# A change to a kernel

A Trainium2 kernel in Tile for eight cores. Each change is traced through the code before it is run; then its result is given, and at the end why.

## The inputs

From the reference program:

~~~python
kernel_name = 'mk_rec_standalone_d1_rec_r8_704400'
_drawn_inputs = setup_float32
def setup_float32(seed: int=0):
    np.random.seed(seed)
    _w = jnp.asarray
    def _rec_inputs():
        import jax
        import jax.numpy as jnp
        _rk = jax.random.key(0)
        r_inputs = -0.00103678 + 1.00048 * jax.random.normal(jax.random.fold_in(_rk, 1), (512, 40, 16), jnp.float32)
        return r_inputs
    r_inputs = _rec_inputs()
    def _L0_rec_setup():
        import jax, jax.numpy as jnp
        import numpy as np
        B, M, D = (256, 40, 16)
        UNITS = [100, 100, 100]
        W_SCALE = 0.05
        key = jax.random.key(0)
        ks = jax.random.split(key, 6)
        inputs = jax.random.normal(ks[0], (B, M, D), dtype=jnp.float32)
        W0 = jax.random.normal(ks[1], (M, M, UNITS[0]), dtype=jnp.float32) * W_SCALE
        W1 = jax.random.normal(ks[2], (M, UNITS[0], UNITS[1]), dtype=jnp.float32) * W_SCALE
        W2 = jax.random.normal(ks[3], (M, UNITS[1], UNITS[2]), dtype=jnp.float32) * W_SCALE
        b0 = jnp.zeros((UNITS[0],), dtype=jnp.float32)
        b1 = jnp.zeros((UNITS[1],), dtype=jnp.float32)
        b2 = jnp.zeros((UNITS[2],), dtype=jnp.float32)
        lin_w = jax.random.normal(ks[4], (sum(UNITS), 1), dtype=jnp.float32) * W_SCALE
        lin_b = jnp.zeros((1,), dtype=jnp.float32)
        return {'inputs': inputs, 'W0': W0, 'W1': W1, 'W2': W2, 'b0': b0, 'b1': b1, 'b2': b2, 'lin_w': lin_w, 'lin_b': lin_b}
    _L0_rec_all = _L0_rec_setup()
    _L0_rec_in = {k: v for k, v in _L0_rec_all.items() if k in ('W0', 'W1', 'W2', 'b0', 'b1', 'b2', 'lin_w', 'lin_b')}
    del _L0_rec_all
    return {'r_inputs': r_inputs, 'L0_rec_W0': _L0_rec_in['W0'], 'L0_rec_W1': _L0_rec_in['W1'], 'L0_rec_W2': _L0_rec_in['W2'], 'L0_rec_b0': _L0_rec_in['b0'], 'L0_rec_b1': _L0_rec_in['b1'], 'L0_rec_b2': _L0_rec_in['b2'], 'L0_rec_lin_w': _L0_rec_in['lin_w'], 'L0_rec_lin_b': _L0_rec_in['lin_b']}
def setup_float32(seed=0):
    import zlib
    import numpy as np
    out = dict(_drawn_inputs(seed))
    spreads = {'L0_rec_b0': (0.0, 0.1), 'L0_rec_b1': (0.0, 0.292), 'L0_rec_b2': (0.0, 0.294)}
    factors = {}
    for name, (base, spread) in spreads.items():
        noise = np.random.default_rng([zlib.crc32(name.encode()), seed]).standard_normal(out[name].shape)
        drawn = base * np.exp(spread * noise) if base else spread * noise
        out[name] = jnp.asarray(drawn.astype(out[name].dtype))
    for name, factor in factors.items():
        out[name] = (out[name] * factor).astype(out[name].dtype)
    return out
def setup_inputs():
    return {k: jnp.asarray(v).astype(jnp.bfloat16) for k, v in setup_float32(0).items()}
~~~

## The kernel

This version passes the check below.

~~~python
import numpy as np
import concourse.bass as bass
import concourse.tile as tile
from concourse import mybir
BF16 = mybir.dt.bfloat16
F32 = mybir.dt.float32
MULT = mybir.AluOpType.mult
ADD = mybir.AluOpType.add
COPY = mybir.ActivationFunctionType.Copy
ENG = mybir.EngineType
M = 40
D = 16
H = 100
JP = 16
JL = 13
NC = 8
BK = 5
CH = 8
GR = 24
ROWS = BK * GR
KD = 60
WIN = M + 1
NT = 1024
NG = NC * JL
LC = BK
XROW = 128 - ROWS
KG = [128 if c < LC else ROWS + (c == LC) for c in range(CH)]
KC = [ROWS + (c == LC) for c in range(CH)]
C_ID, C_SEL = KD, KD + H
SPREAD = 4
C_REP = C_SEL + SPREAD * 128
C_END = C_REP + 128
COPIED = (5, 6, 7, 4)
TWO_ONES = 1.0019378662109375
QC, KC0 = 320, 324
NSEL = M + 1
def input_shard_spec():
    every = ("core_a", "core_b", "hbm")
    return {"r_inputs": (every, None, None), "L0_rec_W2": (every, None, None)}
def _const_table():
    t = np.zeros((H, C_END), np.float32)
    for p in range(H):
        for m in range(KD):
            t[p, m] = float(m % M == p % M)
    for k in range(BK):
        for i in range(GR):
            t[(CH * k + i) % M, C_REP + k * GR + i] = 0.5 if i < CH else 1.0
            for c in range(SPREAD):
                t[CH * k + c, C_SEL + c * 128 + k * GR + i] = 1.0
    for i in range(XROW):
        t[M, C_REP + ROWS + i] = 1.0
        for c in range(SPREAD):
            t[LC * i + c, C_SEL + c * 128 + ROWS + i] = 1.0
    t[:H, C_ID:C_SEL] = np.eye(H)
    return t
def _fold_table():
    f = np.zeros((128, 8), np.float32)
    for p in range(128):
        f[p, p // D] = 1.0
    return f
def kernel(tc, ins, outs):
    nc = tc.nc
    x, w0, w1, w2 = ins["r_inputs"], ins["L0_rec_W0"], ins["L0_rec_W1"], ins["L0_rec_W2"]
    b0, b1, b2 = ins["L0_rec_b0"], ins["L0_rec_b1"], ins["L0_rec_b2"]
    lw, lb = ins["L0_rec_lin_w"], ins["L0_rec_lin_b"]
    out = outs[0]
    const_d = nc.inline_tensor(_const_table().astype(mybir.dt.np(BF16)), name="const_c")
    fold_d = nc.inline_tensor(_fold_table(), name="fold_c")
    with tc.sbuf_pool(name="sb", bufs=1) as sb, tc.psum_pool(name="ps", bufs=1) as ps:
        def bank(name):
            return ps.tile([128, 512], F32, name=name, tag="A", bufs=4)
        def pair(name):
            return ps.tile([128, NT], F32, name=name, tag="B", bufs=2)
        vT = sb.tile([M, H], BF16, name="vT")
        row = sb.tile([1, 64], BF16, name="row")
        rows = sb.tile([1, NC, 64], BF16, name="rows")
        w2t = sb.tile([H, 5, H], BF16, name="w2t")
        l2b = sb.tile([H, H], BF16, name="l2b")
        con = sb.tile([128, C_END], BF16, name="con")
        w1t = sb.tile([M, JL, H], BF16, name="w1t")
        xt = sb.tile([128, NT], BF16, name="xt")
        xp = sb.tile([128, NT], BF16, name="xp")
        P = sb.tile([128, CH, NT], BF16, name="P")
        wall = sb.tile([128, NC, H], BF16, name="wall")
        w0n = sb.tile([M, 5, H], BF16, name="w0n")
        w0t = sb.tile([M, 5, H], BF16, name="w0t")
        s0 = sb.tile([M, 5, H], BF16, name="s0")
        gall = sb.tile([128, NC, CH, JP], BF16, name="gall")
        slin = sb.tile([M, JP], BF16, name="slin")
        s2 = sb.tile([KD, WIN, JP], BF16, name="s2")
        v2 = sb.tile([H, 1 + KD], BF16, name="v2")
        cs = sb.tile([128, 8, NG], F32, name="cs")
        R = sb.tile([128, 8], F32, name="R")
        vec = sb.tile([H, 2], BF16, name="vec")
        bt = sb.tile([H, 2], BF16, name="bt")
        lbt = sb.tile([1, 1], BF16, name="lbt")
        fold = sb.tile([128, 8], F32, name="fold")
        with tc.collective(
            replica_groups=[list(range(NC))],
            shared_outs=[vT[:], wall[0:ROWS], gall[0:ROWS], gall[ROWS:128, :, 0:LC, :], rows[:]], sems=4,
        ) as cc, tc.manual_schedule(engines={ENG.PE, ENG.DVE, ENG.Activation, ENG.Pool, ENG.SP}):
            sem_v, sem_w, sem_g, sem_o = cc.sems
            dummy = sb.tile([128, 512], BF16, name="dummy")
            warm = sb.tile([1, 1], F32, name="warm")
            nc.vector.memset(dummy[:], 0.0)
            nc.vector.memset(xt[:, 0:512].bitcast(F32), TWO_ONES)
            nc.vector.memset(con[:, C_SEL:C_END], 0.0)
            nc.vector.memset(xt[:, 512:NT].bitcast(F32), TWO_ONES)
            xv = x[:, :, :].rearrange("b i d -> i b d")
            def load_x(h, eng):
                eng.dma_start(
                    out=xt[0:M, h * 512:(h + 1) * 512].rearrange("i (b d) -> i b d", d=D),
                    in_=xv[:, h * 32:(h + 1) * 32, :],
                )
            nc.sync.dma_start(out=w2t[:], in_=w2[:, :, :].rearrange("k h l -> h k l"))
            nc.sync.dma_start(out=l2b[:], in_=lw[200:300, :].rearrange("l o -> o l").to_broadcast([H, H]))
            load_x(0, nc.scalar)
            nc.scalar.activation(out=warm[:], in_=dummy[0:1, 0:1], func=COPY)
            pid = nc.sync.partition_id()
            j0 = (13 * pid - 4 * ((pid + 1) >> 3)).with_bounds(min_val=0, max_val=H - JL)
            nc.sync.dma_start(
                out=w0n[:], in_=w0[:, :, :].rearrange("(k r) a j -> r a k j", r=CH)[pid, :, :, :]
            )
            nc.sync.dma_start(
                out=w0t[:], in_=w0[:, :, :].rearrange("a (k r) j -> a r k j", r=CH)[:, pid, :, :]
            )
            nc.sync.dma_start(out=w1t[:], in_=w1[:, bass.ds(j0, JL), :])
            nc.sync.dma_start(out=fold[:], in_=fold_d[:, :])
            nc.sync.dma_start(out=lbt[:], in_=lb[:].unsqueeze(1))
            nc.sync.dma_start(out=bt[:, 0:1], in_=b1[:].unsqueeze(1))
            nc.scalar.dma_start(out=con[0:NSEL, C_SEL:C_END], in_=const_d[0:NSEL, C_SEL:C_END])
            load_x(1, nc.scalar)
            nc.gpsimd.dma_start(out=con[0:H, 0:C_SEL], in_=const_d[:, 0:C_SEL])
            nc.gpsimd.dma_start(out=vec[:], in_=lw[100:300, :].rearrange("(t h) o -> h (t o)", t=2))
            nc.gpsimd.dma_start(out=wall[ROWS:ROWS + 1, LC, :], in_=b0[:].unsqueeze(0))
            nc.gpsimd.dma_start(
                out=gall[ROWS:ROWS + 1, 0:7, LC, 0:JL], in_=lw[0:7 * JL, :].rearrange("(r j) o -> o r j", j=JL)
            )
            nc.gpsimd.dma_start(out=gall[ROWS:ROWS + 1, 7, LC, 0:JL], in_=lw[H - JL:H, :].rearrange("j o -> o j"))
            nc.gpsimd.dma_start(out=bt[:, 1:2], in_=b2[:].unsqueeze(1))
            copied = {}
            for c in COPIED:
                bs = sb.tile([ROWS, NT], BF16, name="bs", tag="bs", bufs=CH)
                nc.sync.dma_start(out=bs[:], in_=xt[c:M:CH, :].unsqueeze(1).to_broadcast([BK, GR, NT]))
                copied[c] = bs
                if c == COPIED[0]:
                    for k in COPIED:
                        if k < LC:
                            nc.sync.dma_start(out=P[ROWS:128, k, :], in_=xt[k:M:LC, :])
            nc.vector.memset(P[96:128, LC, :].bitcast(F32), TWO_ONES)
            nc.vector.memset(s2[:], 0.0)
            nc.vector.memset(slin[:], 0.0)
            nc.vector.memset(cs[:, :, 7 * JL:7 * JL + 1], 1.0)
            nc.vector.memset(cs[:, :, 7 * JL + 1:7 * JL + 4], 0.0)
            def fill(n):
                wp = bank("wp")
                for _ in range(n):
                    nc.tensor.matmul(wp[:], lhsT=dummy[:, 0:128], rhs=dummy[:], start=True, stop=True)
            fill(7)
            v5 = sb.tile([H, 5], BF16, name="v5")
            with nc.allow_low_precision("V feeds a bf16 matmul"):
                for k in range(5):
                    junk = sb.tile([H, H], BF16, name="vjunk", tag="vjunk", bufs=2)
                    nc.vector.scalar_tensor_tensor(
                        out=junk[:], in0=w2t[:, k, :], scalar=1.0, in1=l2b[:], op0=MULT, op1=MULT,
                        accum_out=v5[:, k:k + 1],
                    )
            wid = con[0:M, 0:KD]
            pieces = dict(copied)
            def spread_half(c, h, dst, lo=C_SEL):
                nc.tensor.matmul(
                    dst, lhsT=con[:, lo + c * 128:lo + (c + 1) * 128], rhs=xt[:, h * 512:(h + 1) * 512],
                    start=True, stop=True,
                )
            def replicate(h):
                xr = bank("xr")
                spread_half(0, h, xr[:], lo=C_REP)
                return xr
            def keep(h, xr):
                nc.scalar.activation(out=xp[:, h * 512:(h + 1) * 512], in_=xr[:], func=COPY)
            def spread(c):
                bp = pair("bp")
                for h in range(2):
                    spread_half(c, h, bp[:, h * 512:(h + 1) * 512])
                pieces[c] = bp
            def evac(c):
                bs = sb.tile([128, NT], BF16, name="bs", tag="bs", bufs=CH)
                nc.scalar.activation(out=bs[:], in_=pieces[c][:], func=COPY)
                pieces[c] = bs
            def mult(c, eng=nc.vector):
                n = pieces[c].shape[0]
                eng.tensor_tensor(out=P[0:n, c, :], in0=pieces[c][:], in1=xp[0:n, :], op=MULT)
            def mult_half(c, h, src, eng=nc.vector):
                n = slice(h * 512, (h + 1) * 512)
                q = src.shape[0]
                eng.tensor_tensor(out=P[0:q, c, n], in0=src, in1=xp[0:q, n], op=MULT)
            w1T = sb.tile([H, JL, KD], BF16, name="w1T")
            def turn_w1(j, n):
                w1p = bank("w1p")
                for o in range(n):
                    nc.tensor.matmul(w1p[0:H, o * KD:(o + 1) * KD], lhsT=w1t[:, j + o, :], rhs=wid, start=True, stop=True)
                dst = w1T[:, j:j + n, :].rearrange("h j k -> h (j k)")
                return dst, w1p[0:H, 0:n * KD]
            keep(0, replicate(0))
            vp = bank("vp")
            nc.tensor.matmul(vp[0:5, 0:H], lhsT=v5[:], rhs=con[0:H, C_ID:C_SEL], start=True, stop=True)
            v5T = sb.tile([5, H], BF16, name="v5T")
            nc.vector.tensor_copy(out=v5T[:], in_=vp[0:5, 0:H])
            inc = cc.remote_dma_broadcast_einops(vT[:], v5T[:], remote_sem=sem_v, repeat="R k h -> S (R k) h")
            zero = bank("zero")
            spread_half(0, 0, zero[:])
            xr1 = replicate(1)
            keep(1, xr1)
            zero_h1 = pair("bp")
            spread_half(0, 1, zero_h1[:, 0:512])
            zero1 = sb.tile([128, 512], BF16, name="zero1")
            nc.scalar.activation(out=zero1[:], in_=zero_h1[:, 0:512], func=COPY)
            one = bank("one")
            spread_half(1, 0, one[:])
            dst, w1p = turn_w1(0, 7)
            nc.scalar.activation(out=dst, in_=w1p, func=COPY)
            w1_rest = turn_w1(7, 6)
            nc.vector.tensor_tensor(out=s0[:], in0=w0n[:], in1=w0t[:], op=ADD)
            inc_w = 0
            for k in range(BK):
                for i, n in ((0, min(GR, M - CH * k)), (M - CH * k, GR - M + CH * k)):
                    if n > 0:
                        a, p = (CH * k + i) % M, GR * k + i
                        inc_w += cc.remote_dma_broadcast_einops(
                            wall[p:p + n], s0[a:a + n, k, :], remote_sem=sem_w, repeat="R a j -> S a R j"
                        )
            nc.vector.tensor_copy(out=v2[:, 0:1], in_=vec[:, 0:1])
            mult_half(0, 0, zero[:])
            mult_half(1, 0, one[:])
            cc.wait_inc(sem_v, inc, acquire=[vT[:]])
            v2p = bank("v2p")
            nc.tensor.matmul(v2p[0:H, 0:KD], lhsT=vT[:], rhs=wid, start=True, stop=True)
            nc.vector.tensor_copy(out=v2[:, 1:1 + KD], in_=v2p[0:H, 0:KD])
            nc.vector.tensor_copy(out=w1_rest[0], in_=w1_rest[1])
            mult_half(0, 1, zero1[:], nc.gpsimd)
            spread(2)
            evac(2)
            one = bank("one")
            spread_half(1, 1, one[:])
            mult_half(1, 1, one[:])
            for bk, (j, n) in enumerate(((0, 7), (7, 6))):
                sp = bank("sp")
                spv = sp[0:KD, 0:n * WIN].rearrange("a (j k) -> a j k", k=WIN)
                for o in range(n):
                    nc.tensor.matmul(
                        spv[:, o, :], lhsT=w1T[:, j + o, :], rhs=v2[:, 0:WIN],
                        start=(o == 0), stop=False, skip_group_check=True,
                    )
                nc.tensor.matmul(
                    spv[:, :, 1:WIN], lhsT=v2[:, 1:1 + KD], rhs=w1T[:, j:j + n, 0:M],
                    start=False, stop=True, skip_group_check=True,
                )
                dst = s2[:, :, j:j + n].rearrange("a k j -> a j k")
                if bk == 0:
                    nc.vector.tensor_copy(out=dst, in_=spv)
                else:
                    for o, lhsT, rhs in (
                        (QC, v2[:, 1:1 + KD], bt[:, 0:1]), (KC0, vec[:, 0:1], bt[:, 0:1]), (KC0, vec[:, 1:2], bt[:, 1:2]),
                    ):
                        nc.tensor.matmul(
                            sp[0:lhsT.shape[1], o:o + 1], lhsT=lhsT, rhs=rhs,
                            start=False, stop=True, skip_group_check=True,
                        )
                    nc.scalar.activation(out=dst, in_=spv, func=COPY)
            spread(3)
            evac(3)
            mult(2)
            mult(6)
            nc.vector.tensor_copy(out=slin[:, 0:JL], in_=s2[0:M, 0, 0:JL])
            nc.vector.tensor_copy(out=slin[:, JL:JL + 1], in_=sp[0:M, QC:QC + 1])
            k0 = sb.tile([1, 1], F32, name="k0")
            nc.vector.scalar_tensor_tensor(
                out=k0[:], in0=sp[0:1, KC0:KC0 + 1], scalar=float(D), in1=lbt[:], op0=MULT, op1=ADD
            )
            mult(5, nc.gpsimd)
            inc_g = 0
            for k in range(BK):
                inc_g += cc.remote_dma_broadcast_einops(
                    gall[GR * k:GR * k + GR].rearrange("a r c j -> a r (c j)"),
                    s2[CH * k:CH * k + GR, 1 + CH * k:1 + CH * k + CH, :].rearrange("a c j -> a (c j)"),
                    remote_sem=sem_g, repeat="R a f -> S a R f",
                )
            inc_g += cc.remote_dma_broadcast_einops(
                gall[ROWS:128, :, 0:LC, :], slin[:].rearrange_multi_partition("(i c) j -> i c j", c=LC),
                remote_sem=sem_g, repeat="R i c j -> S i R c j",
            )
            accC = []
            def layer1(c, first=False, last=False):
                for t in range(8):
                    nc.tensor.matmul(
                        accC[t // 4][:, (t % 4) * H:(t % 4 + 1) * H], lhsT=P[0:KC[c], c, t * 128:(t + 1) * 128],
                        rhs=wall[0:KC[c], c, :], start=(first and t % 4 == 0), stop=last, skip_group_check=True,
                    )
            mult(3)
            mult_half(7, 0, pieces[7][:, 0:512])
            mult_half(7, 1, pieces[7][:, 512:NT], nc.gpsimd)
            cc.wait_inc(sem_w, inc_w, acquire=[wall[0:ROWS]])
            accC += [bank("accC"), bank("accC")]
            layer1(0, first=True)
            layer1(1)
            layer1(2)
            layer1(6)
            for h in range(2):
                mult_half(4, h, pieces[4][:, h * 512:(h + 1) * 512])
            cc.wait_inc(sem_g, inc_g, acquire=[gall[0:ROWS], gall[ROWS:128, :, 0:LC, :]])
            nc.vector.tensor_copy(out=gall[:, 7, 0:LC, 0], in_=gall[:, 7, 0:LC, JL])
            nc.vector.memset(gall[:, 7, LC:CH, 0:1], 0.0)
            layer1(5)
            layer1(3)
            layer1(7)
            layer1(4, last=True)
            for bk in range(2):
                av = accC[bk][:, 0:4 * H].rearrange("p (t j) -> p t j", j=H)
                nc.scalar.activation(out=cs[:, bk * 4:bk * 4 + 4, 0:7 * JL], in_=av[:, :, 0:7 * JL], func=COPY)
                nc.scalar.activation(out=cs[:, bk * 4:bk * 4 + 4, 7 * JL + 4:NG], in_=av[:, :, 7 * JL:H], func=COPY)
            for t in range(8):
                acc = pair("accG") if t < 2 else bank("accG")
                for c in range(CH):
                    nc.tensor.matmul(
                        acc[:, 0:NG], lhsT=P[0:KG[c], c, t * 128:(t + 1) * 128], rhs=gall[0:KG[c], :, c, 0:JL],
                        start=(c == 0), stop=(c == CH - 1),
                    )
                junk = sb.tile([128, NG], F32, name="junk", tag="junk", bufs=2)
                nc.vector.scalar_tensor_tensor(
                    out=junk[:], in0=acc[:, 0:NG], scalar=1.0, in1=cs[:, t, :],
                    op0=MULT, op1=MULT, accum_out=R[:, t:t + 1],
                )
            fin = pair("fin")
            for t in range(8):
                nc.tensor.matmul(fin[0:1, t * 8:(t + 1) * 8], lhsT=R[:, t:t + 1], rhs=fold[:], start=True, stop=True)
            nc.vector.tensor_scalar_add(out=row[:], in0=fin[0:1, 0:64], scalar1=k0[:])
            inc = cc.remote_dma_broadcast_einops(rows[:], row[:], remote_sem=sem_o, repeat="R p f -> S p R f")
            cc.wait_inc(sem_o, inc, acquire=[rows[:]])
        nc.sync.dma_start(out=out[:, :].rearrange("n o -> o n"), in_=rows[:].rearrange("p r f -> p (r f)"))
~~~

## The check

Each version is built for the chip and then run in the instruction-level simulator with its race detector on. The run must end, and the outputs must be finite and agree with the reference within bounds. A version can fail by a data race, a semaphore race, a deadlock, NaN or inf, wrong values, a read of memory that it has not written, or a refusal by the build. The simulator fills memory that was never written with NaN and refuses most reads of bytes that still belong to an earlier tile. Tile gives a tile its slot at its first write; tiles of one tag take their slots in the order in which the code first writes them, while other ready work may be reordered; a deadlock over slots is found when the kernel is built. The race detector takes semaphore waits and drains, with what follows from them, as order. Queue order serves between TensorE's matmuls and transposes, except in the row-tile case below; on another engine it does not order a compute instruction's write after an earlier compute instruction's read, whatever the distance. It also counts as data races, when nothing orders them, two engines on one PSUM bank and 32-partition quadrant, reads included; two matmuls from different row tiles of one tiling mode into one bank and quadrant; and two Pool instructions in which different Q7 cores both read or both write the same 16 partitions, the cores being counted from each operand's start partition. A wait on an engine's compute instruction covers its earlier compute instructions. Most reads of SBUF or PSUM bytes last written under another tensor's name are refused, padding included.

## Change 1, to the kernel above

~~~diff
--- before.py
+++ after.py
@@ -12,6 +12,7 @@
 D = 16
 H = 100
 JP = 16
+VP = 6
 JL = 13
 NC = 8
 BK = 5
@@ -71,7 +72,7 @@
             return ps.tile([128, 512], F32, name=name, tag="A", bufs=4)
         def pair(name):
             return ps.tile([128, NT], F32, name=name, tag="B", bufs=2)
-        vT = sb.tile([M, H], BF16, name="vT")
+        vall = sb.tile([H, NC, VP], BF16, name="vall")
         row = sb.tile([1, 64], BF16, name="row")
         rows = sb.tile([1, NC, 64], BF16, name="rows")
         w2t = sb.tile([H, 5, H], BF16, name="w2t")
@@ -97,14 +98,14 @@
         fold = sb.tile([128, 8], F32, name="fold")
         with tc.collective(
             replica_groups=[list(range(NC))],
-            shared_outs=[vT[:], wall[0:ROWS], gall[0:ROWS], gall[ROWS:128, :, 0:LC, :], rows[:]], sems=4,
+            shared_outs=[vall[:], wall[0:ROWS], gall[0:ROWS], gall[ROWS:128, :, 0:LC, :], rows[:]], sems=4,
         ) as cc, tc.manual_schedule(engines={ENG.PE, ENG.DVE, ENG.Activation, ENG.Pool, ENG.SP}):
             sem_v, sem_w, sem_g, sem_o = cc.sems
             dummy = sb.tile([128, 512], BF16, name="dummy")
             warm = sb.tile([1, 1], F32, name="warm")
-            nc.vector.memset(dummy[:], 0.0)
+            nc.vector.memset(con[:, C_SEL:C_END].bitcast(F32), 0.0)
             nc.vector.memset(xt[:, 0:512].bitcast(F32), TWO_ONES)
-            nc.vector.memset(con[:, C_SEL:C_END], 0.0)
+            nc.vector.memset(dummy[:].bitcast(F32), 0.0)
             nc.vector.memset(xt[:, 512:NT].bitcast(F32), TWO_ONES)
             xv = x[:, :, :].rearrange("b i d -> i b d")
             def load_x(h, eng):
@@ -114,6 +115,7 @@
                 )
             nc.sync.dma_start(out=w2t[:], in_=w2[:, :, :].rearrange("k h l -> h k l"))
             nc.sync.dma_start(out=l2b[:], in_=lw[200:300, :].rearrange("l o -> o l").to_broadcast([H, H]))
+            nc.scalar.dma_start(out=con[0:NSEL, C_SEL:C_END], in_=const_d[0:NSEL, C_SEL:C_END])
             load_x(0, nc.scalar)
             nc.scalar.activation(out=warm[:], in_=dummy[0:1, 0:1], func=COPY)
             pid = nc.sync.partition_id()
@@ -128,7 +130,6 @@
             nc.sync.dma_start(out=fold[:], in_=fold_d[:, :])
             nc.sync.dma_start(out=lbt[:], in_=lb[:].unsqueeze(1))
             nc.sync.dma_start(out=bt[:, 0:1], in_=b1[:].unsqueeze(1))
-            nc.scalar.dma_start(out=con[0:NSEL, C_SEL:C_END], in_=const_d[0:NSEL, C_SEL:C_END])
             load_x(1, nc.scalar)
             nc.gpsimd.dma_start(out=con[0:H, 0:C_SEL], in_=const_d[:, 0:C_SEL])
             nc.gpsimd.dma_start(out=vec[:], in_=lw[100:300, :].rearrange("(t h) o -> h (t o)", t=2))
@@ -157,7 +158,8 @@
                 for _ in range(n):
                     nc.tensor.matmul(wp[:], lhsT=dummy[:, 0:128], rhs=dummy[:], start=True, stop=True)
             fill(7)
-            v5 = sb.tile([H, 5], BF16, name="v5")
+            v5 = sb.tile([H, VP], BF16, name="v5")
+            nc.vector.memset(v5[:, 5:VP], 0.0)
             with nc.allow_low_precision("V feeds a bf16 matmul"):
                 for k in range(5):
                     junk = sb.tile([H, H], BF16, name="vjunk", tag="vjunk", bufs=2)
@@ -166,6 +168,7 @@
                         accum_out=v5[:, k:k + 1],
                     )
             wid = con[0:M, 0:KD]
+            inc = cc.remote_dma_broadcast_einops(vall[:], v5[:], remote_sem=sem_v, repeat="R h k -> S h R k")
             pieces = dict(copied)
             def spread_half(c, h, dst, lo=C_SEL):
                 nc.tensor.matmul(
@@ -202,11 +205,6 @@
                 dst = w1T[:, j:j + n, :].rearrange("h j k -> h (j k)")
                 return dst, w1p[0:H, 0:n * KD]
             keep(0, replicate(0))
-            vp = bank("vp")
-            nc.tensor.matmul(vp[0:5, 0:H], lhsT=v5[:], rhs=con[0:H, C_ID:C_SEL], start=True, stop=True)
-            v5T = sb.tile([5, H], BF16, name="v5T")
-            nc.vector.tensor_copy(out=v5T[:], in_=vp[0:5, 0:H])
-            inc = cc.remote_dma_broadcast_einops(vT[:], v5T[:], remote_sem=sem_v, repeat="R k h -> S (R k) h")
             zero = bank("zero")
             spread_half(0, 0, zero[:])
             xr1 = replicate(1)
@@ -232,10 +230,12 @@
             nc.vector.tensor_copy(out=v2[:, 0:1], in_=vec[:, 0:1])
             mult_half(0, 0, zero[:])
             mult_half(1, 0, one[:])
-            cc.wait_inc(sem_v, inc, acquire=[vT[:]])
-            v2p = bank("v2p")
-            nc.tensor.matmul(v2p[0:H, 0:KD], lhsT=vT[:], rhs=wid, start=True, stop=True)
-            nc.vector.tensor_copy(out=v2[:, 1:1 + KD], in_=v2p[0:H, 0:KD])
+            cc.wait_inc(sem_v, inc, acquire=[vall[:]])
+            for k in range(0, KD, M):
+                n = min(M, KD - k)
+                nc.vector.tensor_copy(
+                    out=v2[:, 1 + k:1 + k + n].rearrange("h (r k) -> h r k", k=5), in_=vall[:, 0:n // 5, 0:5]
+                )
             nc.vector.tensor_copy(out=w1_rest[0], in_=w1_rest[1])
             mult_half(0, 1, zero1[:], nc.gpsimd)
             spread(2)
~~~

### Trace

1. The diff, hunk by hunk.
 - New constant `VP = 6`.
 - `vT` [40, 100] becomes `vall` [100, 8, 6] bf16, 96 bytes per partition.
 - `shared_outs` names `vall[:]` in place of `vT[:]`; there are still four semaphores.
 - The memsets of `con` and `dummy` swap places and become F32 through `bitcast`.
 - The scalar-queue load of `con[0:NSEL, C_SEL:C_END]` moves ahead of `load_x(0, ...)`.
 - `v5` grows to [100, 6], and its column 5 is memset.
 - The broadcast on `sem_v` moves up and sends `v5` directly.
 - `vp`, `v5T` and the transposing matmul go (tag A).
 - `v2p` and its matmul go (tag A); two VectorE copies fill `v2[:, 1:61]` from `vall`.

2. Memset legality. C_SEL = 60 + 100 = 160 and C_END = 160 + 512 + 128 = 800. The slice of `con` has 640 bf16, so 320 F32, starting at byte 320, a multiple of 4; the row is 1600 bytes, also a multiple of 4. `dummy` has 512 bf16, so 256 F32. Zero has the same bits in either type. The Trainium skill's VectorE page says a zero memset may be issued over 4-byte words when the count is whole and the start is a multiple of 4. Both meet that.

3. Does the earlier load of `con` overtake the memset? The load writes rows 0 to 40, bytes 320 to 1599, which `con[:, C_SEL:C_END]` has just zeroed. The memset stands before the load in the code and touches the same tile, so Tile puts a wait on the load. `load_x(0)` depends only on the memset of `xt[:, 0:512]`, and `warm` on `dummy`; all three producers are VectorE memsets that wait for nothing. The ScalarE queue therefore has no cycle. Rows 41 to 127 of the selector keep their zeros for the 128-row `lhsT` in `spread_half`. The Pool load of `con[0:H, 0:C_SEL]` is disjoint in bytes.

4. Does the broadcast read an unwritten part of `v5`? `nc.vector.memset(v5[:, 5:VP], 0.0)` writes column 5 on all 100 partitions. `accum_out=v5[:, k:k + 1]` writes columns 0, 1, 2, 3 and 4. The send `cc.remote_dma_broadcast_einops(vall[:], v5[:], ...)` comes after the loop and reads all six, so it waits for the last accumulation and the memset. The accumulations stay inside `allow_low_precision`. Nothing writes `v5` afterwards, so the send's read has no later writer to race with.

5. Shape of the send. The pattern is `"R h k -> S h R k"`: h = 100, R = 8, k = 6, which matches `vall` [100, 8, 6]. It has the form of `"R a j -> S a R j"` for `wall`, where the partition also stays put and the sender indexes the middle dimension. Sender 0 writes bytes 0 to 11 of each row, sender 3 bytes 36 to 47, sender 7 bytes 84 to 95. The slices are disjoint and together cover all 96 bytes. The short runs fall under the DMA page's remark that transfers below 512 bytes are read-modify-write; it states this as a rate matter, and the semaphore counts landed data.

6. Semaphore count. `inc` is assigned by the moved send and next reassigned only by the final send on `sem_o`. Between them only `inc_w` and `inc_g` change. So `cc.wait_inc(sem_v, inc, acquire=[vall[:]])` takes the right number. `sem_v` has one send per core and one wait, so no second phase can fill the count.

7. Can the moved send stall across cores? Of data it needs only `w2t`, `l2b` and VectorE work that precedes any `wait_inc`. Every core thus issues its send before any core must meet its wait. The engine that issues it is not printed, but the earlier Pool and SP loads need no remote data, and the Pool multiplication `mult_half(0, 1, ...)` comes later.

8. The new copies. `range(0, 60, 40)` gives k = 0 and k = 40. First trip: n = 40, output `v2[:, 1:41]` seen as [100, 8, 5], input `vall[:, 0:8, 0:5]`. Last trip: n = 20, output `v2[:, 41:61]` as [100, 4, 5], input `vall[:, 0:4, 0:5]`. There is no middle trip. Column 1 + m receives m = 5r + k; columns 41 to 60 repeat m = 0 to 19. The removed matmul computed `vT` against `wid`, whose entry is 1 where m % 40 matches p % 40, and `vT` row 5R + k held `v5` column k of sender R. The mapping agrees: column 40 reads sender 7's k = 4, column 60 sender 3's k = 4. The removed transpose and selection multiplied by ones and zeros, so the bf16 values also agree.

9. Legality and order of the copies. Both operands are SBUF, start at partition 0 and are bf16; the output at byte 2 is aligned to its element. The Trainium skill's SBUF page asks for element alignment only. Padding column 5 of `vall` is not read. The acquire covers all of `vall`, so the VectorE readers follow the arrival; the `v2` matmuls then depend on three writers: column 0, columns 1 to 40, columns 41 to 60.

10. Tag A with two tiles removed: four slots. The first writes come in the order wp, xr, zero, xr, one, w1p, w1p, one, sp, sp, accC, accC. Is a slot needed that only a later PE instruction frees? The first `one` can take wp's slot, the first w1p xr0's after `keep(0)`, the second w1p xr1's after `keep(1)`. Even taken strictly in rotation, the second w1p would take zero's slot, released by `mult_half(0, 0, ...)`, which needs `xp` and `zero` and no w1p. The later `one` then takes xr1's slot, the two sp tiles those of the first `one` and first w1p, the accC tiles those of the second w1p and later `one`. All have readers that do not depend on the newcomer. Tag B is unchanged.

11. VectorE now waits for `vall` before copying `w1_rest`. PE meanwhile needs tag-A slots freed by w1p0's ScalarE copy and by `mult_half(0, 0)` and `mult_half(1, 0)`, which precede the wait. No cycle forms. The identity at `C_ID` is still loaded but unused, which is harmless.

12. Weighing. The riskiest new access is the VectorE read of remotely written `vall`; `cc.wait_inc(sem_v, inc, acquire=[vall[:]])` closes it. The remaining doubt is the builder's treatment of 12-byte remote runs, which no printed line refuses. The forecast is a pass.

Verdict before the run: it passes the check (chance of passing: 85 in 100).

### Result

The version passed the check.

## Why change 1 passed

A near version failed with a data race:

~~~text
concourse.bass_interp.WorkerRaceCondition: Worker process crashed during simulation: 1 (exit code 1), 2 (exit code 1), 5 (exit code 1), 6 (exit code 1), 7 (exit code 1)
Worker 1 raised bass_rust.RaceCondition: Multi-core race on v2_100: prior op issued by core 0, current op issued by core 0 (detected on core 0)
WRITE(v2_100) without proper synchronization with prior op WRITE(v2_100) that updates collective_0_88 to 4, but this WRITE only waited on collective_0_88 >= 0.
The two writes touch different bytes of one aligned 4-byte SBUF block, which the hardware read-modify-writes as a unit.
[cut]
~~~

From that version to this one (the hunks that bear on the fault; one other is left out):

~~~diff
--- before.py
+++ after.py
@@ -13,4 +13,5 @@
 H = 100
 JP = 16
+VP = 6
 JL = 13
 NC = 8
@@ -72,5 +73,5 @@
         def pair(name):
             return ps.tile([128, NT], F32, name=name, tag="B", bufs=2)
-        v2 = sb.tile([H, 1 + KD], BF16, name="v2")
+        vall = sb.tile([H, NC, VP], BF16, name="vall")
         row = sb.tile([1, 64], BF16, name="row")
         rows = sb.tile([1, NC, 64], BF16, name="rows")
@@ -97,5 +99,5 @@
         with tc.collective(
             replica_groups=[list(range(NC))],
-            shared_outs=[v2[:, 1:1 + M], wall[0:ROWS], gall[0:ROWS], gall[ROWS:128, :, 0:LC, :], rows[:]], sems=4,
+            shared_outs=[vall[:], wall[0:ROWS], gall[0:ROWS], gall[ROWS:128, :, 0:LC, :], rows[:]], sems=4,
         ) as cc, tc.manual_schedule(engines={ENG.PE, ENG.DVE, ENG.Activation, ENG.Pool, ENG.SP}):
             sem_v, sem_w, sem_g, sem_o = cc.sems
@@ -157,5 +159,6 @@
                     nc.tensor.matmul(wp[:], lhsT=dummy[:, 0:128], rhs=dummy[:], start=True, stop=True)
             fill(7)
-            v5 = sb.tile([H, 5], BF16, name="v5")
+            v5 = sb.tile([H, VP], BF16, name="v5")
+            nc.vector.memset(v5[:, 5:VP], 0.0)
             with nc.allow_low_precision("V feeds a bf16 matmul"):
                 for k in range(5):
@@ -166,5 +169,5 @@
                     )
             wid = con[0:M, 0:KD]
-            inc = cc.remote_dma_broadcast_einops(v2[:, 1:1 + M], v5[:], remote_sem=sem_v, repeat="R h k -> S h (R k)")
+            inc = cc.remote_dma_broadcast_einops(vall[:], v5[:], remote_sem=sem_v, repeat="R h k -> S h R k")
             pieces = dict(copied)
             def spread_half(c, h, dst, lo=C_SEL):
@@ -228,6 +231,10 @@
             mult_half(0, 0, zero[:])
             mult_half(1, 0, one[:])
-            cc.wait_inc(sem_v, inc, acquire=[v2[:, 1:1 + M]])
-            nc.vector.tensor_copy(out=v2[:, 1 + M:1 + KD], in_=v2[:, 1:1 + KD - M])
+            cc.wait_inc(sem_v, inc, acquire=[vall[:]])
+            for k in range(0, KD, M):
+                n = min(M, KD - k)
+                nc.vector.tensor_copy(
+                    out=v2[:, 1 + k:1 + k + n].rearrange("h (r k) -> h r k", k=5), in_=vall[:, 0:n // 5, 0:5]
+                )
             nc.vector.tensor_copy(out=w1_rest[0], in_=w1_rest[1])
             mult_half(0, 1, zero1[:], nc.gpsimd)
~~~

The easiest place to break was the remote destination. The deciding rule is in the message: a push and a VectorE write, unordered, into "one aligned 4-byte SBUF block" race, because the hardware rewrites that block as a unit. The Trainium skill's DMA page says only that transfers under 512 B are read-modify-write.

The near version pushed five bf16 values into `v2[:, 1:1 + M]`, so sender R wrote bytes 2+10R to 11+10R. Sender 0's bytes 2 to 11 shared block 0 to 3 with the VectorE write of `v2[:, 0:1]`. Here `cc.wait_inc` executes nothing itself; it holds later accesses, such as those of the acquired columns, not earlier ones. That copy stands before `cc.wait_inc` in the code, so nothing made it wait for the push, as ">= 0" shows. Both ops are on core 0, so this is the likely pair.

Here `VP = 6` gives 12-byte slots at 12R, all multiples of 4, in `vall`, a tile that receives only pushes. `v2` now has only VectorE writers, and their reads of `vall` wait through `cc.wait_inc(sem_v, inc, acquire=[vall[:]])`.

The trace in hindsight. The forecast was right. Step 5 came nearest: it computed the 12-byte slots (0 to 11, 36 to 47, 84 to 95) but tested only that they are disjoint, which the near version's slots were too; it did not test them against 4-byte blocks. Step 9 rightly closes the reads of `vall` by the acquire.

Step 10 is false where it ends the tag A order at "accC, accC": six `accG` banks follow, so there are 18 first writes, not 12. They take slots whose readers do not depend on them.

Step 7 noted an issuing engine that is not printed. The result settles step 12's doubt about 12-byte runs in the simulator; the chip was not run.

To carry over. When several cores push short bf16 runs into one SBUF tile, check that no local VectorE write that is unordered with the pushes shares a 4-byte block with them.
